# A change to a kernel

A Trainium2 kernel in Tile for eight cores. Each change is traced through the code before it is run; then its result is given, and at the end why.

## The reference

~~~python
import numpy as np
import jax
import jax.numpy as jnp
def _softmax(x, axis=-1):
    return jax.nn.softmax(x, axis=axis)
def _gelu(x):
    return jax.nn.gelu(x, approximate=True)
def _silu(x):
    return jax.nn.silu(x)
def _sigmoid(x):
    return jax.nn.sigmoid(x)
def _layernorm(x, axis=-1, eps=1e-05):
    m = jnp.mean(x, axis=axis, keepdims=True)
    v = jnp.var(x, axis=axis, keepdims=True)
    return (x - m) / jnp.sqrt(v + eps)
def _scatter_add(tgt, idx, src, axis=0):
    return tgt.at[idx].add(src)
def _segment_sum(src, seg, n):
    return jax.ops.segment_sum(src, seg, n)
kernel_name = 'mk_adj_resnorm_d2_adj_r2_282e44'
def setup_float32(seed: int=0):
    np.random.seed(seed)
    _w = jnp.asarray
    def _rec_inputs():
        import jax
        import jax.numpy as jnp
        _gk = jax.random.key(0)
        x = -0.0002928 + 1 * jax.random.normal(jax.random.fold_in(_gk, 1), (8, 1024, 128), jnp.float32)
        _a = jax.random.bernoulli(jax.random.fold_in(_gk, 2), 0.00390625, (1024, 1024))
        _a = jnp.logical_or(_a, jnp.swapaxes(_a, -1, -2))
        _a = jnp.logical_or(_a, jnp.eye(1024, dtype=bool))
        _af = _a.astype(jnp.float32)
        _af = _af * jax.random.uniform(jax.random.fold_in(_gk, 3), (1024, 1024), jnp.float32, 0.05, 1)
        adj = _af
        return (x, adj)
    x, adj = _rec_inputs()
    def _L0_gnn_setup():
        import jax, jax.numpy as jnp
        import numpy as np
        N = 2048
        NFEAT, NHID, NCLASS = (128, 256, 128)
        B = 4
        def _slconv(x, adj, S, W):
            support = jnp.einsum('bnf,fh->bnh', x, W)
            weighting = adj * S
            return jnp.einsum('nm,bmh->bnh', weighting, support)
        key = jax.random.key(0)
        ks = jax.random.split(key, 6)
        x = jax.random.normal(ks[0], (B, N, NFEAT), dtype=jnp.float32)
        adj = jax.random.uniform(ks[1], (N, N), dtype=jnp.float32)
        S = jnp.ones((N, N), dtype=jnp.float32)
        W1 = jax.random.normal(ks[2], (NFEAT, NHID), dtype=jnp.float32) / np.sqrt(NFEAT)
        W2 = jax.random.normal(ks[3], (NHID, 2 * NHID), dtype=jnp.float32) / np.sqrt(NHID)
        W3 = jax.random.normal(ks[4], (2 * NHID, NCLASS), dtype=jnp.float32) / np.sqrt(2 * NHID)
        return {'x': x, 'adj': adj, 'S': S, 'W1': W1, 'W2': W2, 'W3': W3}
    _L0_gnn_all = _L0_gnn_setup()
    _L0_gnn_in = {k: v for k, v in _L0_gnn_all.items() if k in ('W1', 'W2', 'W3')}
    del _L0_gnn_all
    def _L1_gnn_setup():
        import jax, jax.numpy as jnp
        import numpy as np
        B, T, D, H = (64, 1024, 128, 128)
        MAX_SKIP = 4
        def _lstm_last(Wih, Whh, bih, bhh, xs):
            N, _, Hd = xs.shape
            bias = bih + bhh
            def step(carry, x_t):
                h, c = carry
                g = x_t @ Wih.T + h @ Whh.T + bias
                i, f, gg, o = jnp.split(g, 4, axis=-1)
                c = jax.nn.sigmoid(f) * c + jax.nn.sigmoid(i) * jnp.tanh(gg)
                h = jax.nn.sigmoid(o) * jnp.tanh(c)
                return ((h, c), None)
            init = (jnp.zeros((N, Hd), xs.dtype), jnp.zeros((N, Hd), xs.dtype))
            (h_last, _), _ = jax.lax.scan(step, init, jnp.swapaxes(xs, 0, 1))
            return h_last
        key = jax.random.key(0)
        ks = jax.random.split(key, 8)
        s = 0.05
        x = jax.random.normal(ks[0], (B, T, D), jnp.float32)
        adj = jax.random.uniform(ks[1], (T, T), jnp.float32) / T
        Wg0 = jax.random.normal(ks[2], (D, H), jnp.float32) * s
        bg0 = jnp.zeros((H,), jnp.float32)
        Wg1 = jax.random.normal(ks[3], (H, H), jnp.float32) * s
        bg1 = jnp.zeros((H,), jnp.float32)
        Wih = jax.random.normal(ks[4], (MAX_SKIP, 4 * H, H), jnp.float32) * s
        Whh = jax.random.normal(ks[5], (MAX_SKIP, 4 * H, H), jnp.float32) * s
        bih = jax.random.normal(ks[6], (MAX_SKIP, 4 * H), jnp.float32) * s
        bhh = jax.random.normal(ks[7], (MAX_SKIP, 4 * H), jnp.float32) * s
        return dict(x=x, adj=adj, Wg0=Wg0, bg0=bg0, Wg1=Wg1, bg1=bg1, Wih=Wih, Whh=Whh, bih=bih, bhh=bhh)
    _L1_gnn_all = _L1_gnn_setup()
    _L1_gnn_in = {k: v for k, v in _L1_gnn_all.items() if k in ('Wg0', 'bg0', 'Wg1', 'bg1', 'Wih', 'Whh', 'bih', 'bhh')}
    del _L1_gnn_all
    return {'x': x, 'adj': adj, 'L0_gnn_W1': _L0_gnn_in['W1'], 'L0_gnn_W2': _L0_gnn_in['W2'], 'L0_gnn_W3': _L0_gnn_in['W3'], 'L1_gnn_Wg0': _L1_gnn_in['Wg0'], 'L1_gnn_bg0': _L1_gnn_in['bg0'], 'L1_gnn_Wg1': _L1_gnn_in['Wg1'], 'L1_gnn_bg1': _L1_gnn_in['bg1'], 'L1_gnn_Wih': _L1_gnn_in['Wih'], 'L1_gnn_Whh': _L1_gnn_in['Whh'], 'L1_gnn_bih': _L1_gnn_in['bih'], 'L1_gnn_bhh': _L1_gnn_in['bhh']}
def reference_float32(x, adj, L0_gnn_W1, L0_gnn_W2, L0_gnn_W3, L1_gnn_Wg0, L1_gnn_bg0, L1_gnn_Wg1, L1_gnn_bg1, L1_gnn_Wih, L1_gnn_Whh, L1_gnn_bih, L1_gnn_bhh):
    import jax
    import jax.numpy as jnp
    def _L0_gnn_ref(x, adj, S, W1, W2, W3):
        import jax, jax.numpy as jnp
        import numpy as np
        N = 2048
        NFEAT, NHID, NCLASS = (128, 256, 128)
        B = 4
        def _slconv(x, adj, S, W):
            support = jnp.einsum('bnf,fh->bnh', x, W)
            weighting = adj * S
            return jnp.einsum('nm,bmh->bnh', weighting, support)
        h = jax.nn.relu(_slconv(x, adj, S, W1))
        h = jax.nn.relu(_slconv(h, adj, S, W2))
        return _slconv(h, adj, S, W3)
    def _L1_gnn_ref(x, adj, Wg0, bg0, Wg1, bg1, Wih, Whh, bih, bhh):
        import jax, jax.numpy as jnp
        import numpy as np
        B, T, D, H = (64, 1024, 128, 128)
        MAX_SKIP = 4
        def _lstm_last(Wih, Whh, bih, bhh, xs):
            N, _, Hd = xs.shape
            bias = bih + bhh
            def step(carry, x_t):
                h, c = carry
                g = x_t @ Wih.T + h @ Whh.T + bias
                i, f, gg, o = jnp.split(g, 4, axis=-1)
                c = jax.nn.sigmoid(f) * c + jax.nn.sigmoid(i) * jnp.tanh(gg)
                h = jax.nn.sigmoid(o) * jnp.tanh(c)
                return ((h, c), None)
            init = (jnp.zeros((N, Hd), xs.dtype), jnp.zeros((N, Hd), xs.dtype))
            (h_last, _), _ = jax.lax.scan(step, init, jnp.swapaxes(xs, 0, 1))
            return h_last
        h = jax.nn.relu(jnp.einsum('ts,bsh->bth', adj, x @ Wg0 + bg0))
        h = jax.nn.relu(jnp.einsum('ts,bsh->bth', adj, h @ Wg1 + bg1))
        Bv, Tv, Hd = h.shape
        for p in range(1, MAX_SKIP + 1):
            nw = Tv // p
            wins = h[:, :nw * p, :].reshape(Bv * nw, p, Hd)
            last = _lstm_last(Wih[p - 1], Whh[p - 1], bih[p - 1], bhh[p - 1], wins)
            idx = jnp.arange(nw) * p + (p - 1)
            h = h.at[:, idx, :].set(last.reshape(Bv, nw, Hd))
        return h
    x = _layernorm(x + _L0_gnn_ref(x, adj, adj, L0_gnn_W1, L0_gnn_W2, L0_gnn_W3), axis=-1)
    x = _layernorm(x + _L1_gnn_ref(x, adj, L1_gnn_Wg0, L1_gnn_bg0, L1_gnn_Wg1, L1_gnn_bg1, L1_gnn_Wih, L1_gnn_Whh, L1_gnn_bih, L1_gnn_bhh), axis=-1)
    return x
_drawn_inputs = setup_float32
def setup_float32(seed=0):
    import zlib
    import numpy as np
    out = dict(_drawn_inputs(seed))
    spreads = {'L1_gnn_bg0': (0.0, 0.1), 'L1_gnn_bg1': (0.0, 0.487)}
    factors = {'L1_gnn_Whh': 8.0, 'L1_gnn_bih': 3.003, 'L1_gnn_bhh': 3.059}
    for name, (base, spread) in spreads.items():
        noise = np.random.default_rng([zlib.crc32(name.encode()), seed]).standard_normal(out[name].shape)
        drawn = base * np.exp(spread * noise) if base else spread * noise
        out[name] = jnp.asarray(drawn.astype(out[name].dtype))
    for name, factor in factors.items():
        out[name] = (out[name] * factor).astype(out[name].dtype)
    return out
def setup_inputs():
    return {k: jnp.asarray(v).astype(jnp.bfloat16) for k, v in setup_float32(0).items()}
def reference(**inputs):
    out = reference_float32(**{k: v.astype(jnp.float32) for k, v in inputs.items()})
    return jax.tree.map(lambda v: v.astype(jnp.bfloat16), out)
~~~

## The kernel

This version passes the check below.

~~~python
from contextlib import ExitStack
import concourse.bass as bass
import concourse.tile as tile
from concourse import mybir
from concourse.replica_groups import get_cc_xor_peer_info
ENG = mybir.EngineType
BF = mybir.dt.bfloat16
F32 = mybir.dt.float32
ACT = mybir.ActivationFunctionType
ALU = mybir.AluOpType
PSUM = bass.MemoryType.PSUM
P = 128
EPS = 1e-5
STREAMS = ((0, 384), (384, 768), (768, 1024))
GATES = (1, 0, 3, 2)
def input_shard_spec():
    return {"x": (("core_a", "core_b", "hbm"), None, None)}
def kernel(tc, ins, outs):
    nc = tc.nc
    out = outs[0]
    x, adj = ins["x"], ins["adj"]
    with (
        tc.tile_pool(name="const", bufs=1) as const,
        tc.tile_pool(name="work", bufs=2) as work,
        tc.tile_pool(name="cell", bufs=4) as cell,
    ):
        ones = const.tile([P, 512], BF, name="ones")
        nc.vector.memset(ones[:], 1.0)
        xs = const.tile([P, 8, P], BF, name="xs")
        for hf in range(2):
            nc.scalar.dma_start(
                out=xs[:, hf * 4:hf * 4 + 4, :], in_=x[0, hf * 512:hf * 512 + 512].rearrange("(t p) f -> p t f", p=P)
            )
        w1 = const.tile([P, 256], BF, name="w1")
        nc.scalar.dma_start(out=w1[:], in_=ins["L0_gnn_W1"][:, :])
        at = const.tile([P, 8, 1024], BF, name="at")
        wt = const.tile([P, 8, 1024], BF, name="wt")
        for nt in range(8):
            nc.sync.dma_start_transpose(
                out=at[:, :, nt * P:(nt + 1) * P], in_=adj[nt * P:(nt + 1) * P, :]
            )
        w2 = const.tile([P, 2, 512], BF, name="w2")
        nc.sync.dma_start(out=w2[:], in_=ins["L0_gnn_W2"].rearrange("(k p) h -> p k h", p=P))
        w3 = const.tile([P, 4, P], BF, name="w3")
        nc.sync.dma_start(out=w3[:], in_=ins["L0_gnn_W3"].rearrange("(k p) h -> p k h", p=P))
        wg = []
        for l in range(2):
            t = const.tile([P, P], BF, name=f"wg{l}")
            nc.sync.dma_start(out=t[:], in_=ins[f"L1_gnn_Wg{l}"][:, :])
            wg.append(t)
        bg0 = const.tile([P, P], BF, name="bg0")
        nc.sync.dma_start(out=bg0[:], in_=ins["L1_gnn_bg0"].rearrange("(o h) -> o h", o=1).to_broadcast([P, P]))
        bg1 = const.tile([P, P], BF, name="bg1")
        nc.gpsimd.memset(bg1[:], 0.0)
        nc.sync.dma_start(out=bg1[0:1, :], in_=ins["L1_gnn_bg1"].rearrange("(o h) -> o h", o=1))
        wihT = const.tile([P, 1, 2048], BF, name="wihT")
        whhT = const.tile([P, 1, 1536], BF, name="whhT")
        nc.sync.dma_start_transpose(out=wihT[:], in_=ins["L1_gnn_Wih"].rearrange("s g h -> (s g) h"))
        nc.sync.dma_start_transpose(out=whhT[:], in_=ins["L1_gnn_Whh"][1:4].rearrange("s g h -> (s g) h"))
        bias = const.tile([P, 2048], BF, name="bias")
        nc.gpsimd.memset(bias[:], 0.0)
        nc.sync.dma_start(out=bias[0:1, :], in_=ins["L1_gnn_bih"].rearrange("(o s) g -> o (s g)", o=1))
        nc.sync.dma_start(out=bias[1:2, :], in_=ins["L1_gnn_bhh"].rearrange("(o s) g -> o (s g)", o=1))
        mhalf = const.tile([P, 8], F32, name="mhalf")
        nc.vector.memset(mhalf[:], -0.5)
        frac = const.tile([P, 1], BF, name="frac")
        nc.vector.memset(frac[:], 1.0 / P)
        ident = const.tile([P, P], BF, name="ident")
        nc.gpsimd.memset(ident[:], 1.0)
        nc.gpsimd.affine_select(
            out=ident[:], in_=ident[:], pattern=[[-1, P]], base=0, channel_multiplier=1,
            compare_op=ALU.is_equal, fill=0.0,
        )
        warm = work.tile([P, 1], BF, name="warm")
        nc.scalar.activation(warm[:], ones[:, 0:1], ACT.Sigmoid)
        mine = [const.tile([P, 2 + (i < 2), P], BF, name=f"mine{i}") for i in range(3)]
        every = [const.tile([P, 8, 2 + (i < 2), P], BF, name=f"every{i}") for i in range(3)]
        for t in every:
            nc.gpsimd.memset(t[:].rearrange("p a b c -> p (a b c)"), 0.0)
        def centered(t, k, name):
            s = work.tile([P, k], F32, name="s" + name)
            for i in range(0, k, 2):
                nc.vector.tensor_reduce(
                    out=s[:, i:i + 2], in_=t[:, i:i + 2, :], axis=mybir.AxisListType.X, op=ALU.add, negate=True
                )
            nc.vector.tensor_scalar_mul(out=s[:], in0=s[:], scalar1=1.0 / P)
            c = const.tile([P, k, P], BF, name="c" + name)
            nc.gpsimd.tensor_tensor(
                out=c[:], in0=t[:], in1=s[:].rearrange("p (k o) -> p k o", o=1).to_broadcast([P, k, P]), op=ALU.add
            )
            return c
        x1 = const.tile([P, 8, P], BF, name="x1")
        yb = const.tile([P, 1024], BF, name="yb")
        sq = const.tile([P, 1024], BF, name="sq")
        u0 = const.tile([P, 8, P], BF, name="u0")
        rstd = const.tile([P, 8], F32, name="rstd")
        toss = const.tile([P, 2], F32, name="toss")
        h0T = const.tile([P, 1024], BF, name="h0T")
        u1 = const.tile([P, 8, P], BF, name="u1")
        x1T = const.tile([P, 1024], BF, name="x1T")
        epst = const.tile([P, 1], F32, name="epst")
        nc.vector.memset(epst[:], EPS)
        cmat = const.tile([P, P], BF, name="cmat")
        nc.gpsimd.tensor_scalar(out=cmat[:], in0=ident[:], scalar1=1.0 / P, scalar2=None, op0=ALU.subtract)
        H = const.tile([P, 1024], BF, name="H")
        last = const.tile([P, 256], BF, name="last")
        psum = ExitStack()
        banks = psum.enter_context(tc.tile_pool(name="banks", bufs=8, space=PSUM))
        if True:
            def mm():
                return banks.tile([P, 512], F32, name="bank")
            a2p = [[mm() for nh in range(2)] for c in range(2)]
            ps = mm()
            for i in range(8):
                nc.tensor.matmul(ps[:], lhsT=ones[:, :P], rhs=ones[:], start=True, stop=True)
            h1 = const.tile([P, 8, 256], BF, name="h1")
            def layer2(i):
                for nh in range(i // 4 + 1):
                    hi = min(i + 1, nh * 4 + 4)
                    for c in range(2):
                        nc.tensor.matmul(
                            a2p[c][nh][:, :hi * P - nh * 512], lhsT=h1[:, i, c * P:(c + 1) * P],
                            rhs=wt[:, i, nh * 512:hi * P], start=i == nh * 4, stop=i == 7, skip_group_check=True,
                        )
                    if nh == i // 4:
                        for mt in range(i):
                            for c in range(2):
                                nc.tensor.matmul(
                                    a2p[c][nh][:, i * P - nh * 512:(i + 1) * P - nh * 512],
                                    lhsT=h1[:, mt, c * P:(c + 1) * P], rhs=wt[:, mt, i * P:(i + 1) * P],
                                    start=False, stop=False, skip_group_check=True,
                                )
            for nt in range(8):
                ns = slice(nt * P, (nt + 1) * P)
                nc.vector.tensor_tensor(out=wt[:, :, ns], in0=at[:, :, ns], in1=at[:, :, ns], op=ALU.mult)
                ps = mm()
                for mt in range(8):
                    nc.tensor.matmul(ps[:, :P], lhsT=xs[:, mt, :], rhs=wt[:, mt, ns], start=mt == 0, stop=mt == 7)
                a1 = work.tile([P, P], BF, name="a1")
                nc.scalar.activation(a1[:], ps[:, :P], ACT.Copy)
                ps = mm()
                nc.tensor.matmul(ps[:, :256], lhsT=a1[:], rhs=w1[:], start=True, stop=True)
                nc.scalar.activation(h1[:, nt, :], ps[:, :256], ACT.Relu)
            for nt in range(8):
                layer2(nt)
            xc = centered(xs, 8, "x")
            w3c = centered(w3, 4, "w")
            s3 = const.tile([P, 8, P], BF, name="s3")
            a2 = const.tile([P, 2, 1024], BF, name="a2")
            h2 = const.tile([P, 4, 1024], BF, name="h2")
            def evac_relu(eng, out, ps):
                if eng:
                    nc.vector.tensor_scalar_max(out=out, in0=ps, scalar1=0.0)
                else:
                    nc.scalar.activation(out, ps, ACT.Relu)
            def evac(eng, out, ps):
                if eng:
                    nc.vector.tensor_copy(out=out, in_=ps)
                else:
                    nc.scalar.activation(out, ps, ACT.Copy)
            def hidden(nh, hcs):
                ns = slice(nh * 512, nh * 512 + 512)
                for hc in hcs:
                    ps = mm()
                    for k in range(2):
                        nc.tensor.matmul(ps[:], lhsT=w2[:, k, hc * P:(hc + 1) * P], rhs=a2[:, k, ns], start=k == 0, stop=k == 1)
                    evac_relu(hc % 2, h2[:, hc, ns], ps[:])
            def support(nh):
                ps = mm()
                for q in range(4):
                    nt = nh * 4 + q
                    for k in range(4):
                        nc.tensor.matmul(
                            ps[:, q * P:(q + 1) * P], lhsT=h2[:, k, nt * P:(nt + 1) * P], rhs=w3c[:, k, :],
                            start=k == 0, stop=k == 3,
                        )
                evac(1 - nh, s3[:, nh * 4:nh * 4 + 4, :], ps[:].rearrange("p (a b) -> p a b", a=4))
            def aggregate(pt, lhs, w, lo, hi, mts, start=False):
                for mt in mts:
                    nc.tensor.matmul(
                        pt, lhsT=lhs[:, mt, :], rhs=w[:, mt, lo:hi], start=start and mt == 0, stop=mt == 7,
                        skip_group_check=True,
                    )
            for nh in range(2):
                for c in range(2):
                    evac(c, a2[:, c, nh * 512:nh * 512 + 512], a2p[c][nh][:])
            hidden(0, range(4))
            hidden(1, range(4))
            support(0)
            support(1)
            nc.scalar.activation(toss[:, 0:1], s3[:, 4, 0:1], ACT.Sqrt, bias=epst[:], scale=0.0)
        manual = ExitStack()
        manual.enter_context(tc.manual_schedule(engines={ENG.PE, ENG.Activation, ENG.DVE, ENG.Pool}))
        yp = [None] * 4
        def third(nh, m0):
            for g in range(2):
                q = nh * 2 + g
                if m0 == 0:
                    yp[q] = mm()[:, :256]
                    for i in range(2):
                        nc.tensor.matmul(
                            yp[q][:, i * P:i * P + P], lhsT=xc[:, q * 2 + i, :], rhs=ident[:], start=i == 0, stop=False,
                            skip_group_check=True,
                        )
                aggregate(yp[q], s3, wt, q * 256, q * 256 + 256, range(m0, m0 + 4))
        def squares(q):
            nc.scalar.activation(sq[:, q * 256:q * 256 + 256], yp[q], ACT.Square)
        def plain(eng, q):
            evac(eng, yb[:, q * 256:q * 256 + 256], yp[q])
        def scale(nh):
            ts = slice(nh * 4, nh * 4 + 4)
            vp = mm()
            for q in range(4):
                lo = nh * 512 + q * P
                nc.tensor.matmul(vp[:, q:q + 1], lhsT=sq[:, lo:lo + P], rhs=frac[:], start=True, stop=True)
            nc.scalar.activation(rstd[:, ts], vp[:, :4], ACT.Sqrt, bias=epst[:])
            nc.vector.reciprocal(out=rstd[:, ts], in_=rstd[:, ts])
        def first_weights(nh):
            ps = mm()
            for q in range(4):
                lo = nh * 512 + q * P
                nc.tensor.matmul(ps[:, q * P:(q + 1) * P], lhsT=yb[:, lo:lo + P], rhs=wg[0][:], start=True, stop=True)
            for q in range(4):
                nt = nh * 4 + q
                nc.vector.scalar_tensor_tensor(
                    out=u0[:, nt, :], in0=ps[:, q * P:(q + 1) * P], scalar=rstd[:, nt:nt + 1], in1=bg0[:],
                    op0=ALU.mult, op1=ALU.add,
                )
        def residual_rows(nh):
            ts = slice(nh * 4, nh * 4 + 4)
            ps = mm()
            for q in range(4):
                lo = nh * 512 + q * P
                nc.tensor.matmul(ps[:, q * P:(q + 1) * P], lhsT=yb[:, lo:lo + P], rhs=ident[:], start=True, stop=True)
            if nh == 0:
                for q in range(4):
                    nc.scalar.activation(x1[:, q, :], ps[:, q * P:(q + 1) * P], ACT.Copy, scale=rstd[:, q:q + 1])
            else:
                nc.vector.tensor_tensor(
                    out=x1[:, ts, :], in0=ps[:].rearrange("p (a b) -> p a b", a=4),
                    in1=rstd[:, ts].rearrange("p (a o) -> p a o", o=1).to_broadcast([P, 4, P]), op=ALU.mult,
                )
        def residual_columns(nh):
            ps = mm()
            for q in range(4):
                nc.tensor.matmul(ps[:, q * P:(q + 1) * P], lhsT=x1[:, nh * 4 + q, :], rhs=ident[:], start=True, stop=True)
            nc.scalar.activation(x1T[:, nh * 512:nh * 512 + 512], ps[:], ACT.Copy)
        third(0, 0)
        third(0, 4)
        squares(0)
        plain(1, 1)
        squares(1)
        plain(1, 0)
        third(1, 0)
        scale(0)
        first_weights(0)
        third(1, 4)
        squares(2)
        squares(3)
        plain(0, 2)
        plain(1, 3)
        hp = [None] * 4
        def first(nh, m0, m1):
            for g in range(2):
                q = nh * 2 + g
                if m0 == 0:
                    hp[q] = mm()[:, :256]
                aggregate(hp[q], u0, at, q * 256, q * 256 + 256, range(m0, m1), start=m0 == 0)
        up = [None] * 4
        def second_bias(nh):
            for g in range(2):
                up[nh * 2 + g] = mm()
                for i in range(2):
                    nc.tensor.matmul(
                        up[nh * 2 + g][:, i * P:i * P + P], lhsT=ones[:, :P], rhs=bg1[:], start=i == 0, stop=False,
                        skip_group_check=True,
                    )
        def rectify(nh):
            for g in range(2):
                q = nh * 2 + g
                evac_relu(g, h0T[:, q * 256:q * 256 + 256], hp[q])
        def second_weights(nh):
            for g in range(2):
                q = nh * 2 + g
                for i in range(2):
                    nt = q * 2 + i
                    nc.tensor.matmul(
                        up[q][:, i * P:i * P + P], lhsT=h0T[:, nt * P:(nt + 1) * P], rhs=wg[1][:], start=False, stop=True,
                        skip_group_check=True,
                    )
                evac(g, u1[:, q * 2:q * 2 + 2, :], up[q][:, :256].rearrange("p (a b) -> p a b", a=2))
        first(0, 0, 4)
        scale(1)
        first_weights(1)
        nc.scalar.activation(toss[:, 1:2], rstd[:, 4:5], ACT.Sigmoid)
        first(1, 0, 4)
        first(0, 4, 8)
        rectify(0)
        second_bias(0)
        first(1, 4, 7)
        second_weights(0)
        first(1, 7, 8)
        rectify(1)
        second_bias(1)
        second_weights(1)
        sp = [None] * 3
        def second(i, m0):
            lo, hi = STREAMS[i]
            if m0 == 0:
                sp[i] = mm()
            aggregate(sp[i][:, :hi - lo], u1, at, lo, hi, range(m0, m0 + 4), start=m0 == 0)
            if m0:
                evac_relu(1, H[:, lo:hi], sp[i][:, :hi - lo])
        residual_rows(0)
        second(0, 0)
        residual_rows(1)
        second(1, 0)
        residual_columns(0)
        residual_columns(1)
        slots = [(1, 0, q * 256, 256, {}) for q in range(4)]
        for p in (2, 3, 4):
            parts = STREAMS if p > 2 else [(q * 256, q * 256 + 256) for q in range(4)]
            states = [{} for _ in parts]
            slots += [(p, t, lo // p, hi // p - lo // p, st) for t in range(p) for (lo, hi), st in zip(parts, states)]
        last_slot = len(slots) - 1
        gate = [None] * len(slots)
        tmp = [{} for _ in slots]
        def columns(i):
            p, t, w0, nw, _ = slots[i]
            return H[:, p * w0 + t:p * w0 + t + p * (nw - 1) + 1:p]
        def inputs(i):
            p, t, w0, nw, _ = slots[i]
            if p == 1:
                pair = [mm() for _ in range(2)]
                view = pair[0].rearrange("p (a b) -> p a b", a=2)
                gate[i] = ([None, view[:, 0, :], view[:, 1, :], pair[1][:, :256]], view, {1: 0, 2: 0, 3: 1})
            else:
                view = mm().rearrange("p (a b) -> p a b", a=4)[:, :, :nw]
                gate[i] = ([view[:, s, :] for s in range(4)], view[:, 0 if t else 1:3, :], {})
            started = set()
            for s in ((1, 2, 3) if t == 0 else (0, 1, 2, 3)):
                col = (p - 1) * 512 + GATES[s] * P
                b = gate[i][2].get(s, 0)
                nc.tensor.matmul(
                    gate[i][0][s], lhsT=bias[:, col:col + P], rhs=ones[:, :nw], start=b not in started, stop=False,
                    skip_group_check=True,
                )
                started.add(b)
                nc.tensor.matmul(
                    gate[i][0][s], lhsT=wihT[:, 0, col:col + P], rhs=columns(i), start=False, stop=t == 0,
                    skip_group_check=True,
                )
        def carried(i):
            p, t, w0, nw, st = slots[i]
            if t:
                for s in range(4):
                    col = (p - 2) * 512 + GATES[s] * P
                    nc.tensor.matmul(
                        gate[i][0][s], lhsT=whhT[:, 0, col:col + P], rhs=st["h"], start=False, stop=True,
                        skip_group_check=True,
                    )
        busy = mm()
        def filler(n):
            nc.tensor.matmul(busy[:, :n], lhsT=ident[:], rhs=ones[:, :n], start=True, stop=True)
        def gates(i):
            p, t, w0, nw, _ = slots[i]
            sg = tmp[i]["sg"] = cell.tile([P, 3, 256], BF, name="sg")
            gg = tmp[i]["gg"] = cell.tile([P, 256], BF, name="gg")
            nc.scalar.activation(sg[:, 0 if t else 1:3, :nw], gate[i][1], ACT.Sigmoid)
            nc.scalar.activation(gg[:, :nw], gate[i][0][3], ACT.Tanh)
        def products(i):
            p, t, w0, nw, st = slots[i]
            sg, gg = tmp[i]["sg"], tmp[i]["gg"]
            c = tmp[i]["c"] = cell.tile([P, 256], BF, name="c")
            if t:
                fc = tmp[i]["fc"] = cell.tile([P, 256], BF, name="fc")
                ig = tmp[i]["ig"] = cell.tile([P, 256], BF, name="ig")
                nc.vector.tensor_tensor(out=fc[:, :nw], in0=sg[:, 0, :nw], in1=st["c"], op=ALU.mult)
                nc.vector.tensor_tensor(out=ig[:, :nw], in0=sg[:, 1, :nw], in1=gg[:, :nw], op=ALU.mult)
            else:
                nc.vector.tensor_tensor(out=c[:, :nw], in0=sg[:, 1, :nw], in1=gg[:, :nw], op=ALU.mult)
            st["c"] = c[:, :nw]
        def total(i):
            p, t, w0, nw, st = slots[i]
            if t:
                fc, ig = tmp[i]["fc"], tmp[i]["ig"]
                nc.vector.tensor_tensor(out=tmp[i]["c"][:, :nw], in0=fc[:, :nw], in1=ig[:, :nw], op=ALU.add)
        def squash(i):
            nw = slots[i][3]
            tmp[i]["tc"] = cell.tile([P, 256], BF, name="tc_")
            nc.scalar.activation(tmp[i]["tc"][:, :nw], tmp[i]["c"][:, :nw], ACT.Tanh)
        def output(i):
            p, t, w0, nw, st = slots[i]
            if t < p - 1:
                h = cell.tile([P, 256], BF, name="h")
                st["h"] = dst = h[:, :nw]
            else:
                dst = last[:, w0:w0 + nw] if p == 4 else columns(i)
            nc.vector.tensor_tensor(out=dst, in0=tmp[i]["sg"][:, 2, :nw], in1=tmp[i]["tc"][:, :nw], op=ALU.mult)
        zs, fin, mvs = [None] * 2, [None] * 4, [None] * 4
        def quads(t, half):
            return t[:, half * 512:half * 512 + 512].rearrange("p (j q) -> p q j", q=4)
        def add_first(half):
            z = cell.tile([P, 2, 3, P], BF, name="z")
            zs[half] = z
            nc.gpsimd.tensor_tensor(out=z[:, 0], in0=quads(H, half)[:, 0:3, :], in1=quads(x1T, half)[:, 0:3, :], op=ALU.add)
        def square_first(half):
            z = zs[half]
            nc.gpsimd.tensor_tensor(out=z[:, 1], in0=z[:, 0], in1=z[:, 0], op=ALU.mult)
        def rows_first(half):
            z = zs[half]
            ps = fin[half] = mm().rearrange("p (a b) -> p a b", a=4)
            for r in range(3):
                nc.tensor.matmul(ps[:, r, :], lhsT=z[:, 0, r, :], rhs=cmat[:], start=True, stop=True)
            for r in range(3):
                for i in range(2):
                    nc.tensor.matmul(ps[:, 3, i * 4 + r:i * 4 + r + 1], lhsT=z[:, i, r, :], rhs=frac[:], start=True, stop=True)
        def variance_first(half):
            mv = mvs[half] = cell.tile([P, 4], F32, name="mv")
            ps = fin[half]
            nc.vector.tensor_copy(out=mv[:, :3], in_=ps[:, 3, 0:3])
            yield
            nc.vector.tensor_tensor(out=mv[:, :3], in0=mv[:, :3], in1=ps[:, 3, 0:3], op=ALU.mult)
            yield
            nc.vector.scalar_tensor_tensor(
                out=mv[:, :3], in0=ps[:, 3, 4:7], scalar=EPS, in1=mv[:, :3], op0=ALU.add, op1=ALU.subtract
            )
            yield
        def power(i, k):
            nc.gpsimd.tensor_tensor(out=mvs[i][:, :k], in0=mvs[i][:, :k], in1=mhalf[:, :k], op=ALU.pow)
        def scale_first(half, r):
            nc.vector.tensor_scalar_mul(out=mine[half][:, r, :], in0=fin[half][:, r, :], scalar1=mvs[half][:, r:r + 1])
        def rows_last(half):
            ps = fin[2 + half] = mm().rearrange("p (a b) -> p a b", a=4)
            nc.tensor.matmul(ps[:, 0, :], lhsT=quads(x1T, half)[:, 3, :], rhs=cmat[:], start=True, stop=False)
            nc.tensor.matmul(ps[:, 0, :], lhsT=last[:, half * P:half * P + P], rhs=cmat[:], start=False, stop=True)
        def variance_last(half):
            mvs[2 + half] = mv = cell.tile([P, 4], F32, name="mv")
            st = cell.tile([P, 6], F32, name="st")
            ag = cell.tile([P, 2], F32, name="ag")
            nc.vector.bn_stats(out=st[:], in_=fin[2 + half][:, 0, :])
            yield
            nc.vector.bn_aggr(out=ag[:], in_=st[:])
            yield
            nc.vector.tensor_scalar_add(out=mv[:, 0:1], in0=ag[:, 1:2], scalar1=EPS)
            yield
        def gather(i):
            def dst(rk, half):
                t = out[rk].rearrange("r (h j q) f -> h j r q f", h=2, q=4)
                return t[half, :, :, 3] if i == 2 else t[half, :, :, 0:3]
            own, rest = mine[i], every[i]
            parts = ((i, slice(0, 3)),) if i < 2 else ((0, 0), (1, 1))
            for half, sl in parts:
                nc.sync.dma_start(out=dst(slice(0, 1), half)[:, 0], in_=own[:, sl])
            for arm in tc.SwitchCoreId([ENG.Pool]):
                rk = arm.logical % 8
                if rk == 0:
                    if i == 0:
                        cc.wait_entry_barrier(synchronizes=[t[:] for t in every])
                    cc.wait_inc(cc.sems[i], 80, acquire=[rest[:, 1:8]])
                else:
                    peer = get_cc_xor_peer_info(arm.logical, rk, node_id_4=arm.node_id_4)
                    cc.remote_dma(
                        rest[:, rk], own[:], remote_sem=cc.sems[i], pid=peer.peer_pid,
                        routing_id=peer.peer_routing_id, dma_engine_mask=peer.peer_dma_mask,
                    )
            for half, sl in parts:
                nc.sync.dma_start(out=dst(slice(1, 8), half), in_=rest[:, 1:8, sl])
        second(0, 4)
        second(1, 4)
        inputs(0)
        inputs(1)
        second(2, 0)
        second(2, 4)
        inputs(2)
        inputs(3)
        v = [variance_first(0), variance_first(1)]
        w = [variance_last(0), variance_last(1)]
        final = ExitStack()
        for i in range(len(slots)):
            carried(i)
            gates(i)
            products(i)
            vs = {25: v[0], 29: v[1]}.get(i)
            if i:
                squash(i - 1)
                if vs:
                    next(vs)
                output(i - 1)
                if vs:
                    next(vs)
            total(i)
            if vs:
                next(vs)
            for half, at_slots in enumerate(((27, 27, 28), (31, 31, 32))):
                for r, k in enumerate(at_slots):
                    if k == i:
                        scale_first(half, r)
            for j, dep in ((i + 1, True), (i + 2, False)):
                if 3 < j < len(slots) and (slots[j][1] == 0) == dep:
                    inputs(j)
                    if dep:
                        filler(256)
            if i == 20:
                cc = final.enter_context(
                    tc.collective(replica_groups=[list(range(8))], shared_outs=[t[:] for t in every], sems=3)
                )
                add_first(0)
                square_first(0)
            if i == 21:
                add_first(1)
            if i == 24:
                rows_first(0)
            if i == 25:
                power(0, 3)
                square_first(1)
            if i == 28:
                rows_first(1)
                gather(0)
            if i == 29:
                power(1, 3)
            if i == 32:
                rows_last(0)
        squash(last_slot)
        next(w[0])
        output(last_slot)
        rows_last(1)
        next(w[0])
        next(w[0])
        power(2, 1)
        for _ in range(3):
            next(w[1])
        power(3, 1)
        nc.scalar.activation(mine[2][:, 0, :], fin[2][:, 0, :], ACT.Copy, scale=mvs[2][:, 0:1])
        nc.vector.tensor_scalar_mul(out=mine[2][:, 1, :], in0=fin[3][:, 0, :], scalar1=mvs[3][:, 0:1])
        gather(1)
        gather(2)
        final.close()
        manual.close()
        psum.close()
~~~

## The check

Each version is built for the chip and then run in the instruction-level simulator with its race detector on. The run must end, and the outputs must be finite and agree with the reference within bounds. A version can fail by a data race, a semaphore race, a deadlock, NaN or inf, wrong values, a read of memory that it has not written, or a refusal by the build. The simulator fills memory that was never written with NaN and refuses most reads of bytes that still belong to an earlier tile. Tile gives a tile its slot at its first write; tiles of one tag take their slots in the order in which the code first writes them, while other ready work may be reordered; a deadlock over slots is found when the kernel is built.

## Change 1, to the kernel above

~~~diff
--- before.py
+++ after.py
@@ -107,9 +107,11 @@
         psum = ExitStack()
         banks = psum.enter_context(tc.tile_pool(name="banks", bufs=8, space=PSUM))
         if True:
+            free = [banks.tile([P, 512], F32, name="bank") for _ in range(8)]
+            a2p = [[free.pop(0) for nh in range(2)] for c in range(2)]
             def mm():
-                return banks.tile([P, 512], F32, name="bank")
-            a2p = [[mm() for nh in range(2)] for c in range(2)]
+                free.append(free.pop(0))
+                return free[-1]
             ps = mm()
             for i in range(8):
                 nc.tensor.matmul(ps[:], lhsT=ones[:, :P], rhs=ones[:], start=True, stop=True)
@@ -130,19 +132,30 @@
                                     lhsT=h1[:, mt, c * P:(c + 1) * P], rhs=wt[:, mt, i * P:(i + 1) * P],
                                     start=False, stop=False, skip_group_check=True,
                                 )
-            for nt in range(8):
+            manual = ExitStack()
+            manual.enter_context(tc.manual_schedule(engines={ENG.PE, ENG.Activation, ENG.DVE, ENG.Pool}))
+            a1s = [None] * 8
+            def layer1(nt):
                 ns = slice(nt * P, (nt + 1) * P)
                 nc.vector.tensor_tensor(out=wt[:, :, ns], in0=at[:, :, ns], in1=at[:, :, ns], op=ALU.mult)
                 ps = mm()
                 for mt in range(8):
                     nc.tensor.matmul(ps[:, :P], lhsT=xs[:, mt, :], rhs=wt[:, mt, ns], start=mt == 0, stop=mt == 7)
-                a1 = work.tile([P, P], BF, name="a1")
-                nc.scalar.activation(a1[:], ps[:, :P], ACT.Copy)
+                a1s[nt] = work.tile([P, P], BF, name="a1")
+                nc.scalar.activation(a1s[nt][:], ps[:, :P], ACT.Copy)
+            def expand1(nt):
                 ps = mm()
-                nc.tensor.matmul(ps[:, :256], lhsT=a1[:], rhs=w1[:], start=True, stop=True)
+                nc.tensor.matmul(ps[:, :256], lhsT=a1s[nt][:], rhs=w1[:], start=True, stop=True)
                 nc.scalar.activation(h1[:, nt, :], ps[:, :256], ACT.Relu)
             for nt in range(8):
-                layer2(nt)
+                layer1(nt)
+                if nt:
+                    expand1(nt - 1)
+                if nt > 1:
+                    layer2(nt - 2)
+            expand1(7)
+            layer2(6)
+            layer2(7)
             xc = centered(xs, 8, "x")
             w3c = centered(w3, 4, "w")
             s3 = const.tile([P, 8, P], BF, name="s3")
@@ -184,13 +197,12 @@
             for nh in range(2):
                 for c in range(2):
                     evac(c, a2[:, c, nh * 512:nh * 512 + 512], a2p[c][nh][:])
+            free += [t for pair in a2p for t in pair]
             hidden(0, range(4))
             hidden(1, range(4))
             support(0)
             support(1)
             nc.scalar.activation(toss[:, 0:1], s3[:, 4, 0:1], ACT.Sqrt, bias=epst[:], scale=0.0)
-        manual = ExitStack()
-        manual.enter_context(tc.manual_schedule(engines={ENG.PE, ENG.Activation, ENG.DVE, ENG.Pool}))
         yp = [None] * 4
         def third(nh, m0):
             for g in range(2):
~~~

### Trace

1. The diff, hunk by hunk.
   - Hunk 1: eight PSUM tiles of tag `bank` are made once. `a2p` pops four, and `mm()` becomes a rotation that moves `free[0]` to the end and returns it.
   - Hunk 2: `manual_schedule` now opens before layer 1. The layer-1 loop is split into `layer1` and `expand1`, staggered with `layer2`, with `a1s` (tag `a1`, two slots).
   - Hunk 3: `free += [t for pair in a2p for t in pair]` returns the four banks, and the later opening of `manual` is removed.

2. Staggered layer 1. Trip 0 runs `layer1(0)`. Trip 2 runs `layer1(2)`, `expand1(1)`, `layer2(0)`. The tail runs `expand1(7)`, `layer2(6)`, `layer2(7)`.
   - Does `a1` overrun two slots? `layer1(2)` writes the third tile, and the reader of the first, `expand1(0)`, was emitted in trip 1. Nothing ahead of it on PE or ScalarE needs a later instruction.
   - Does `layer2(i)` read unwritten data? It reads `wt` columns up to `(i+1)*P` and `h1[:, 0..i]`. `layer1(i)` and `expand1(i)` precede it in every trip and in the tail.

3. Accumulation in `a2p`. `layer2` still runs i = 0..7, with `start=i == nh * 4` as the first write of each bank. The PSUM page of the Trainium skill says that `first_mm` clears written-bits for the whole bank and that later matmuls overwrite where the bit is clear. New columns of each i therefore overwrite first and then add. During this phase `free` holds only banks 4 to 7, so no `mm()` result is an `a2p` bank. This holds.

4. Rotation before the merge. The warm-up takes bank 4, and the loop and its tail make 16 calls, each drained by its activation before four more calls. After 17 calls `free` is 5,6,7,4. The merge gives the cycle 5,6,7,4,0,1,2,3; number these positions 0 to 7 and the calls after the merge from 0.

5. Does the rotation ever return a bank whose contents are still needed? Earlier, each `mm()` was a new tile, and its slot could be taken only after the old tile's accesses. Now every call returns one of the same eight tiles. Tile's tracking orders the accesses as the code writes them, but it does not save contents from a later write.
   - `hidden` takes calls 0–7 and `support` takes 8, 9 (positions 0, 1). All are drained at once.
   - `yp[0..3]` take calls 10–13 (positions 2–5), `scale(0)` 14 (6), `first_weights(0)` 15 (7).
   - `hp[0]`, `hp[1]` take 16, 17 (0, 1). `scale(1)` takes 18 (position 2) and `first_weights(1)` 19 (position 3), after `squares` and `plain` read `yp[0]` and `yp[1]`.
   - `hp[2]`, `hp[3]` take 20, 21 (4, 5), after `plain(0, 2)` and `plain(1, 3)`.
   - `up[0..3]` take 22–25 (6, 7, 0, 1). Positions 0 and 1 were read by `rectify(0)`.
   - `residual_rows(0)` 26 (2), `sp[0]` 27 (3), `residual_rows(1)` 28 (4), `sp[1]` 29 (5), `residual_columns` 30, 31 (6, 7).
   
   Nothing live is lost up to here.

6. The recurrence prologue. `busy = mm()` is call 32, position 0. It advances the rotation although `filler` has not written it yet.
   - `second(0, 4)` and `second(1, 4)` drain positions 3 and 5.
   - `inputs(0)`, p = 1, takes two: calls 33, 34, positions 1, 2.
   - `inputs(1)`: calls 35, 36, positions 3, 4.
   - `second(2, 0)`: call 37, position 5, drained by `second(2, 4)`.
   - `inputs(2)`: calls 38, 39, positions 6, 7.
   - `inputs(3)`: calls 40, 41, positions 0 and 1.

   Position 1 is `pair[0]` of slot 0, and it now also serves as `pair[1]` of slot 3. Has slot 0 been consumed? `gates(0)` is emitted only in the first trip of `for i in range(len(slots))`, after all four `inputs` calls. It has not.

7. The effect by bytes. For slot 0, `view = pair[0].rearrange("p (a b) -> p a b", a=2)`, so gate s = 1 sits in columns 0–255 and s = 2 in 256–511. For slot 3, s = 3 goes to `pair[1][:, :256]`, the same columns 0–255, with `start=b not in started` true. The bias matmul overwrites slot 0's input-gate sums, and the `wihT` matmul adds slot 3's cell-candidate sums. Columns 256–511 keep their data, since clearing bits changes no data. `gates(0)` then applies `Sigmoid` to `gate[0][1]`: its first half is slot 3's candidate pre-activation for H columns 768–1023, in place of slot 0's input gate.

8. Could it instead be a race or a hang? All these matmuls are on PE in manual order, and the PSUM page says PSUM writes land in issue order there. ScalarE's read is a tracked dependency on PE's last write to the same tile. PE waits on nothing later in the code. The bytes are finite and belong to the same live tile, so neither the NaN fill nor the stale-tile check applies.

9. Size of the error. `products(0)` forms c from the wrong sigmoid, and `output(0)` writes H columns 0–255, a quarter of the nodes. The values also feed p = 2, 3 and 4 through `columns(i)`. With `bg1` spread 0.487 summed through `adj`, H is of order one to two and gate sums are near one, so the sigmoids differ by tenths. The hidden value moves by nearly a tenth against a normalised output of unit scale.

10. The remaining rotation. `filler` writes position 0 while it is shared. `inputs(4)` at i = 3 takes call 42 and its `filler` follows `gates(3)`. Slot 10 takes position 0 at i = 8, with no `filler` until i = 11. Slot 18 takes it at i = 16, with the next `filler` at i = 20. Slot 26 takes it after the last `filler`. `fin[0]` (call 65) and `fin[1]` (call 70) are read before reuse. No second overwrite appears.

11. Weighing. Step 6 gives one fault, certain on every schedule because the issue order fixes it: nine banks are claimed from eight, and slot 0's input gate is overwritten before it is read. Nothing found stops the build or the run. The forecast is finite, wrong outputs, mainly in the first 256 rows of each batch element. The only doubt is how wide the bounds are.

Verdict before the run: it gives wrong values (chance of passing: 5 in 100).

### Result

The version gave wrong values.

~~~text
AssertionError: relative error 5.124378e-02 > 2e-2
assert 0.05124378063423844 < 0.02
~~~

## Trying a fix

Steps 6 and 7 found this fault: slot 3's `pair[1]` overwrites slot 0's input gate, giving `relative error 5.124378e-02` against `2e-2`. Dropping only `busy` leaves nine claims, so `sp[2]` must also be claimed before the eight gate banks.

~~~diff
--- before.py
+++ after.py
@@ -319,5 +319,5 @@
         def second(i, m0):
             lo, hi = STREAMS[i]
-            if m0 == 0:
+            if sp[i] is None:
                 sp[i] = mm()
             aggregate(sp[i][:, :hi - lo], u1, at, lo, hi, range(m0, m0 + 4), start=m0 == 0)
@@ -372,7 +372,7 @@
                         skip_group_check=True,
                     )
-        busy = mm()
+        sp[2] = mm()
         def filler(n):
-            nc.tensor.matmul(busy[:, :n], lhsT=ident[:], rhs=ones[:, :n], start=True, stop=True)
+            nc.tensor.matmul(free[0][:, :n], lhsT=ident[:], rhs=ones[:, :n], start=True, stop=True)
         def gates(i):
             p, t, w0, nw, _ = slots[i]
~~~

`sp[2]` takes position 0, and slots 0 to 3 take 1 to 7 and then 0, after `second(2, 4)` drained it. Each `filler` writes the next bank in rotation, whose gates or products were already read. The new risk is the shift by one call: `fin[0]` sits at position 0 until call 72 and `fin[1]` at 5, neither overwritten early. Engine order is unchanged, so a hang is unlikely. A second hidden value error is the remaining doubt. Chance of passing: 91 in 100.

The patched version passed the check.

The pass confirms that one advance claim of `sp[2]` and a `filler` that makes no claim of its own keep slot 0's input gate, as a recount of the calls also shows; the patched version was not run on a chip. The patch cures the fault and leaves the stagger, the rotation and all four prologue `inputs` calls. It gives up the separate claim for `busy`, whose bank the rotation already shared with later slots. No hunk was tested alone, and the recount shows no other place to mend.

## Why change 1 failed

The deciding rule is that Tile orders accesses to one tile as the code writes them, so columns of a bank that are written for a new use before their last read is issued lose their contents. Before the change each `mm()` made a new tile, which took a slot only after an old tile's accesses. A chip would be harmed too: the PSUM page of the Trainium skill states that PSUM writes land in issue order.

The trace in hindsight. Steps 6 and 7 decided it, and both hold: calls 33 and 41 are both position 1 modulo eight, and the columns and the gate are named rightly.

Step 9's sizes, such as "H of order one to two", are estimates no run shows. The message settles the doubt left in step 11: the error is about 2.6 times the bound. The claim in step 8 of finite values without a race agrees with the message.

Step 10's sharing of `busy` is harmless on recount in the failing version: slot k from 4 to 26 takes call 38 + k, so slots 10, 18 and 26 use position 0. Slot 32, which step 10 does not list, uses it at call 72, after the calls for `fin[0]` and `fin[1]`. No `filler` falls between the inputs and the gates of these slots. In the patched version `filler` writes `free[0]`, and each of its ten uses finds there a bank whose gates were already issued for reading.

To carry over. When fresh pool tiles are replaced by a fixed rotation of tiles, number the calls and check that each tile's last read is issued before the first write to the same bytes made through a later call that returns it, above all where several slots are filled ahead of a loop.
